# A change to a kernel

A Trainium2 kernel in Tile for eight cores. Each change is traced through the code before it is run; then its result is given, and at the end why.

## The inputs

From the reference program:

~~~python
kernel_name = 'mk_early_fusion_d1_tok_img1024_r4_20f143'
~~~

The reference program's inputs, by name, type and shape, before any split over the cores:

~~~text
x: bfloat16 [16, 256, 64, 2]
txt: bfloat16 [16, 128, 256]
L0_tok_log_dt: bfloat16 [256]
L0_tok_inv_A_real: bfloat16 [256, 64]
L0_tok_A_imag: bfloat16 [256, 64]
L0_tok_B_ri: bfloat16 [256, 64, 2]
L0_attn_rby: bfloat16 [3]
L0_attn_Wq: bfloat16 [256, 256]
L0_attn_bq: bfloat16 [256]
L0_attn_Wk: bfloat16 [256, 256]
L0_attn_bk: bfloat16 [256]
L0_attn_Wv: bfloat16 [256, 256]
L0_attn_bv: bfloat16 [256]
L0_attn_Wo: bfloat16 [256, 256]
L0_attn_bo: bfloat16 [256]
L0_attn_ln_gamma: bfloat16 [256]
L0_attn_ln_beta: bfloat16 [256]
L0_ffn_shared_up: bfloat16 [2, 128, 256]
L0_ffn_shared_down: bfloat16 [2, 256, 128]
L0_ffn_routed_up: bfloat16 [16, 128, 256]
L0_ffn_routed_down: bfloat16 [16, 256, 128]
L0_ffn_router_w: bfloat16 [16, 256]
~~~

## The kernel

This version passes the check below. Parts that the changes do not touch are left out, as marked.

~~~python
import math
from contextlib import nullcontext
import numpy as np
import concourse.bass as bass
import concourse.tile as tile
from concourse import mybir
from concourse.masks import make_identity
F32 = mybir.dt.float32
BF = mybir.dt.bfloat16
ACT = mybir.ActivationFunctionType
ALU = mybir.AluOpType
AX = mybir.AxisListType
ALL = ("core_a", "core_b", "hbm")
GROUPS = [list(range(8))]
S = 384
def input_shard_spec():
    return {
        "x": (None, ALL, None, None),
        "txt": (ALL, None, None),
        "L0_tok_log_dt": (ALL,),
        "L0_tok_inv_A_real": (ALL, None),
        "L0_tok_A_imag": (ALL, None),
        "L0_tok_B_ri": (ALL, None, None),
    }
def _pos_table():
    pos = np.zeros((128, 3), np.float64)
    p = np.arange(128)
    pos[:, 0] = 2 * p
    pos[:, 1] = 2 * p + 1
    pos[:, 2] = 256 + p
    i_even = np.arange(0, 256, 2, dtype=np.float64)
    den = np.power(10000.0, 2.0 * i_even / 256)
    t = pos[:, :, None] / den[None, None, :] / (2 * math.pi)
    return t.astype(np.float32)
MROW = np.zeros((128, 4), np.float32)
# ... lines 36 to 39 left out
def kernel(tc, ins, outs):
    nc = tc.nc
    out = outs[0]
    with (
        tc.sbuf_pool(name="const", bufs=1) as cp,
        tc.sbuf_pool(name="small", bufs=6) as sp,
        tc.psum_pool(name="ps", bufs=2) as pp,
    ):
        with tc.sbuf_pool(name="early", bufs=1) as ep:
            st = _early(tc, nc, ins, cp, ep, pp)
        with tc.sbuf_pool(name="work", bufs=2, reuse_waits="tile") as wp:
            _late(tc, nc, out, cp, sp, wp, pp, st)
def _early(tc, nc, ins, cp, ep, pp):
    V, A, G, T = nc.vector, nc.scalar, nc.gpsimd, nc.tensor
    def ps2(dtype=F32):
        if dtype == F32:
            return pp.tile([128, 2, 512], F32, tag="s", name="pss")
        return pp.tile([128, 2, 1024], BF, tag="s", name="psz")
    def psc(dtype=F32):
        if dtype == F32:
            return pp.tile([128, 512], F32, tag="c", name="psc")
        return pp.tile([128, 1024], BF, tag="c", name="psd")
    def ps(dtype=F32):
        if dtype == F32:
            return pp.tile([128, 512], F32, tag="a", name="psa")
        return pp.tile([128, 1024], BF, tag="a", name="psb")
    idb = cp.tile([128, 128], BF, name="idb")
    make_identity(nc, idb[:])
    prm = ep.tile([16, 2, 128], BF, name="prm")
    nc.sync.dma_start(out=prm[:, 0, :], in_=ins["L0_tok_inv_A_real"][:, :].rearrange("(g h) n -> g (h n)", h=2))
    ldt = ep.tile([16, 2], BF, name="ldt")
    nc.sync.dma_start(out=ldt[:], in_=ins["L0_tok_log_dt"][:].rearrange("(g h) -> g h", h=2))
    nc.sync.dma_start(out=prm[:, 1, :], in_=ins["L0_tok_A_imag"][:, :].rearrange("(g h) n -> g (h n)", h=2))
    bri = ep.tile([16, 128, 2], BF, name="bri")
    nc.sync.dma_start(out=bri[:], in_=ins["L0_tok_B_ri"][:, :, :].rearrange("(g h) n r -> g (h n) r", h=2))
    rby = cp.tile([128, 3], BF, name="rby")
    nc.sync.dma_start(out=rby[:], in_=ins["L0_attn_rby"][:].partition_broadcast(128))
    ctn = ep.tile([128, 4, 128], BF, name="ctn")
    nc.sync.dma_start(out=ctn[:], in_=ins["x"][:, :, :, :].rearrange("c (m f) n r -> (c m) f (n r)", f=4))
    t0 = ep.tile([128, 3, 128], F32, name="t0")
    post = nc.inline_tensor(_pos_table(), name="postab")
    nc.sync.dma_start(out=t0[:], in_=post[:, :, :])
    wrm = cp.tile([1, 2], F32, name="wrm")
# ... lines 83 to 85 left out
    for nm in ("Wq", "Wk", "Wv", "Wo"):
        w = ep.tile([128, 2, 256], BF, name="n" + nm)
        nc.sync.dma_start(out=w[:], in_=ins["L0_attn_" + nm][:, :].rearrange("(o p) i -> p o i", p=128))
        wn[nm] = w
    bqn = ep.tile([8, 32], BF, name="bqn")
    nc.sync.dma_start(out=bqn[:], in_=ins["L0_attn_bq"][:].rearrange("(o d) -> o d", o=8))
    msk = cp.tile([128, 4], F32, name="msk")
    mskd = nc.inline_tensor(MROW, name="mskd")
    nc.sync.dma_start(out=msk[:], in_=mskd[:, :])
    txt = cp.tile([128, 2, 256], BF, name="txt")
    nc.sync.dma_start(out=txt[:], in_=ins["txt"][:, :, :].rearrange("b p d -> p b d"))
    bc = {}
    for nm in ("bv", "bo", "ln_gamma", "ln_beta"):
        w = cp.tile([128, 256], BF, name="c" + nm)
        nc.sync.dma_start(out=w[:], in_=ins["L0_attn_" + nm][:].partition_broadcast(128))
        bc[nm] = w
    rwn = ep.tile([16, 256], BF, name="rwn")
    nc.sync.dma_start(out=rwn[:], in_=ins["L0_ffn_router_w"][:, :])
    wbuf = cp.tile([128, 9216], BF, name="wbuf")
# ... lines 105 to 113 left out
    scl = cp.tile([128, 8], F32, name="scl")
# ... lines 115 to 117 left out
    ang = ep.tile([128, 3, 256], F32, name="ang")
    pe = cp.tile([128, 3, 256], F32, name="pe")
    ldb = ep.tile([16, 2, 64], BF, name="ldb")
# ... lines 121 to 126 left out
    ex = ep.tile([128, 2, 16], F32, name="ex")
    A.activation(ex[:], pv[:, 0:2, :], ACT.Exp)
    B2 = ep.tile([128, 2, 16], F32, name="B2")
# ... lines 130 to 133 left out
    BIG = 12582912.0
    G.tensor_scalar(pe[:], ang[:], BIG, BIG, ALU.add, ALU.subtract)
    G.tensor_sub(ang[:], ang[:], pe[:])
    P = ep.tile([128, 2, 17, 16], F32, name="P")
    U = ep.tile([128, 2, 16], F32, name="U")
    sq = ep.tile([128, 2, 16], F32, name="sq")
# ... lines 140 to 155 left out
    ct = ep.tile([128, 16, 2, 16], BF, name="ct")
# ... lines 157 to 162 left out
    Yb = ep.tile([128, 16, 2, 2, 4, 16], BF, name="Yb")
    G1 = ep.tile([128, 4, 16], F32, name="G1")
    G2 = ep.tile([128, 4, 2, 16], F32, name="G2")
    def products(eng, a, t):
        if t == 0:
            in1 = G1[:, a, :].unsqueeze(2).unsqueeze(3).to_broadcast([128, 16, 2, 16])
        else:
            in1 = G2[:, a].rearrange("p r g -> p g r").unsqueeze(3).to_broadcast([128, 16, 2, 16])
        return eng.tensor_mul(Yb[:, :, t, :, a, :], ct[:], in1)
# ... lines 172 to 176 left out
    Pb = ep.tile([128, 2, 64, 16], BF, name="Pb")
    V.memset(Pb[:, 0, 0:1, :], 1.0)
    V.memset(Pb[:, 1, 0:1, :], 0.0)
    m1 = ep.tile([128, 2, 16, 16], F32, name="m1")
    m2 = ep.tile([128, 2, 16, 16], F32, name="m2")
    def level(k):
        n = 1 << k
        src = P[:, :, 1 : n + 1, :]
        zr = P[:, 0:1, n : n + 1, :].to_broadcast([128, 2, n, 16])
        zi = P[:, 1:2, n : n + 1, :].to_broadcast([128, 2, n, 16])
        V.tensor_mul(m1[:, :, 0:n, :], src, zr)
        V.tensor_mul(m2[:, :, 0:n, :], src, zi)
        dst = (P if n < 16 else Pb)[:, :, n + 1 : 2 * n + 1, :]
        V.tensor_sub(dst[:, 0], m1[:, 0, 0:n, :], m2[:, 1, 0:n, :])
        V.tensor_add(dst[:, 1], m1[:, 1, 0:n, :], m2[:, 0, 0:n, :])
# ... lines 192 to 194 left out
    pebo = cp.tile([128, 3, 256], F32, name="pebo")
    upT = cp.tile([128, 18, 2, 128], BF, name="upT")
    dnT = cp.tile([128, 18, 256], BF, name="dnT")
    def expert_weights(e0, eng=None):
        cpy = A.copy if eng is None else eng.tensor_copy
        for src, dst in ((upn, upT), (dnn, dnT)):
# ... lines 201 to 216 left out
    ZZ = ep.tile([128, 4, 2, 16], F32, name="ZZ")
    zt = ep.tile([128, 2, 3, 2, 16], F32, name="zt")
    def zsq(o, z):
        q = zt[:, 0, 0]
        V.tensor_mul(q, z, z)
        V.scalar_tensor_tensor(o[:, 1, :], z[:, 0, :], 2.0, z[:, 1, :], ALU.mult, ALU.mult)
        V.tensor_sub(o[:, 0, :], q[:, 0, :], q[:, 1, :])
    def zmul(o, z, w, n):
        a, b_ = zt[:, 0, 0:n], zt[:, 1, 0:n]
        V.tensor_mul(a, z, w[:, 0:1, :].unsqueeze(1).to_broadcast([128, n, 2, 16]))
        V.tensor_mul(b_, z, w[:, 1:2, :].unsqueeze(1).to_broadcast([128, n, 2, 16]))
        V.tensor_sub(o[0], a[:, :, 0, :], b_[:, :, 1, :])
        V.tensor_add(o[1], a[:, :, 1, :], b_[:, :, 0, :])
# ... lines 230 to 235 left out
    z32 = ep.tile([128, 2, 16], BF, name="z32")
    V.tensor_copy(z32[:], ZZ[:, 0])
    level(4)
    b1 = ep.tile([128, 2, 31, 16], BF, name="b1")
    b2 = ep.tile([128, 2, 31, 16], BF, name="b2")
# ... lines 241 to 250 left out
    Ks = [ep.tile([128, 16, 64], BF, name="Ks%d" % h) for h in range(2)]
# ... lines 252 to 285 left out
    hk = cp.tile([128, 2, 2, 256], BF, name="hk")
# ... lines 287 to 298 left out
    with tc.issue_after(last.ins):
        V.tensor_scalar(scl[:, 1:2], rby[:, 0:1], 0.1, 1.0, ALU.mult, ALU.add)
        V.tensor_scalar(scl[:, 4:5], rby[:, 1:2], 1e-6, 1e-5, ALU.mult, ALU.add)
        V.scalar_tensor_tensor(scl[:, 2:3], rby[:, 1:2], 0.05, scl[:, 1:2], ALU.mult, ALU.add)
        V.scalar_tensor_tensor(scl[:, 3:4], rby[:, 2:3], 0.05, scl[:, 1:2], ALU.mult, ALU.add)
        V.scalar_tensor_tensor(scl[:, 2:3], rby[:, 2:3], 0.15, scl[:, 2:3], ALU.mult, ALU.add)
        V.tensor_scalar(scl[:, 5:6], rby[:, 2:3], 0.1 * math.sin(2.0 * math.pi * 0.5), 1.0, ALU.mult, ALU.add)
        V.tensor_scalar(scl[:, 2:3], scl[:, 2:3], 0.25, None, ALU.mult)
    gam = cp.tile([128, 256], F32, name="gam")
    wT = {}
    for nm in ("Wk", "Wq"):
        w = cp.tile([128, 2, 16, 32], BF, name="t" + nm)
        if nm == "Wk":
            V.memset(w[:], 0.0)
        p = ps(BF)
        for o in range(2):
            for i in range(2):
                T.transpose(p[:, i * 256 + o * 128 : i * 256 + o * 128 + 128], wn[nm][:, o, i * 128 : i * 128 + 128], idb[:])
        for i in range(2):
            pv = p[:, i * 256 : i * 256 + 256].rearrange("p (h d) -> p h d", d=16)
            A.copy(w[:, i, :, 0:16], pv)
            if nm == "Wq":
                A.copy(w[:, i, :, 16:32], pv)
        wT[nm] = w
    for nm in ("Wv", "Wo"):
        w = cp.tile([128, 2, 256], BF, name="t" + nm)
        p = ps(BF)
        for o in range(2):
            for i in range(2):
                T.transpose(p[:, i * 256 + o * 128 : i * 256 + o * 128 + 128], wn[nm][:, o, i * 128 : i * 128 + 128], idb[:])
        A.copy(w[:].rearrange("p i o -> p (i o)"), p[:, 0:512])
        wT[nm] = w
    bq2 = ep.tile([8, 2, 2, 16], BF, name="bq2")
    G.tensor_copy(bq2[:], bqn[:].rearrange("o (h d) -> o h d", h=2).unsqueeze(2).to_broadcast([8, 2, 2, 16]))
    bcol = cp.tile([128, 4], F32, name="bcol")
    p = ps(BF)
    for u in range(2):
        T.transpose(p[64 * u : 64 * u + 64, 0:8], bq2[:].rearrange("o h r d -> o (h r d)"), idb[0:8, 0:8])
    for u in range(2):
        V.tensor_copy(bcol[64 * u : 64 * u + 64, :], p[64 * u : 64 * u + 64, u:8:2])
    onesb = cp.tile([128, 128], BF, name="onesb")
    V.memset(onesb[:], 1.0)
    hpw = cp.tile([128, 4], F32, name="hpw")
    G.memset(hpw[:, 0:3], -0.5)
    G.memset(hpw[:, 3:4], 0.5)
    wsq = ep.tile([128, 512], F32, name="wsq")
    wac = ep.tile([128, 1], F32, name="wac")
    wab = ep.tile([128, 1], BF, name="wab")
    cc1 = cp.tile([128, 1], F32, name="cc1")
    with tc.issue_after(ksq.ins):
        A.activation(wsq[:], wn["Wk"][:].rearrange("p o i -> p (o i)"), ACT.Square, accum_out=wac[:])
    V.tensor_scalar(wab[:], wac[:], 1.0 / 256.0, None, ALU.mult)
    p = ps()
    T.matmul(p[:, 0:1], lhsT=onesb[:], rhs=wab[:], start=True, stop=True)
    V.tensor_copy(cc1[:], p[:, 0:1])
    G.tensor_tensor(cc1[:], cc1[:], hpw[:, 3:4], ALU.pow)
    G.tensor_tensor(cc1[:], cc1[:], msk[:, 1:2], ALU.mult)
    rw = cp.tile([128, 2, 16], BF, name="rw")
    p = ps(BF)
    for i in range(2):
        T.transpose(p[:, 16 * i : 16 * i + 16], rwn[:, 128 * i : 128 * i + 128], idb[0:16, 0:16])
    V.tensor_copy(rw[:].rearrange("p i e -> p (i e)"), p[:, 0:32])
    return dict(
        txt=txt, hk=hk, pe=pe, pebo=pebo, bc=bc, scl=scl, gam=gam, wT=wT, bcol=bcol, cc1=cc1, rw=rw, upn=upn, dnn=dnn, wbuf=wbuf,
        idb=idb, onesb=onesb, hpw=hpw, msk=msk, ps=ps, ps2=ps2, psc=psc, upT=upT, dnT=dnT, ksv=ksv, last=last,
    )
def _late(tc, nc, out, cp, sp, wp, pp, st_):
    V, A, G, T = nc.vector, nc.scalar, nc.gpsimd, nc.tensor
    txt, hk, pe, pebo, bc, scl, gam, wT, bcol, cc1, rw, upn, dnn, wbuf, idb, onesb, hpw, msk, ps, ps2, psc, upT, dnT, ksv, last = (
        st_[k]
        for k in "txt hk pe pebo bc scl gam wT bcol cc1 rw upn dnn wbuf idb onesb hpw msk ps ps2 psc upT dnT ksv last".split()
    )
    QT = [cp.tile([128, 4, S], BF, name="QT%d" % b) for b in range(2)]
    KT = [cp.tile([128, 4, S], BF, name="KT%d" % b) for b in range(2)]
    Vp = [cp.tile([128, 3, 16, 17], BF, name="Vp%d" % b) for b in range(2)]
    xr = [cp.tile([128, 3, 256], F32, name="xr%d" % b) for b in range(2)]
    hb = [cp.tile([128, 3, 256], F32, name="hb%d" % b) for b in range(2)]
    h2 = [cp.tile([128, 3, 256], F32, name="h2%d" % b) for b in range(2)]
    xb1 = [cp.tile([128, 3, 256], BF, name="xb1%d" % b) for b in range(2)]
    xT2 = [cp.tile([128, 2, S], BF, name="xT2%d" % b) for b in range(2)]
    osb = [cp.tile([128, 3, 256], BF, name="osb%d" % b) for b in range(2)]
    gB = [cp.tile([128, 16, S], BF, name="gB%d" % b) for b in range(2)]
    gd = [nc.dram_tensor("gd%d" % b, [16, S], BF) for b in range(2)]
    sums = cp.tile([128, 2, 3, 16], F32, name="sums")
    for b in range(2):
        V.memset(Vp[b][:, :, :, 16:17], 1.0)
    def stats(src, eps, nm):
        st = sp.tile([128, 6], F32, name="st" + nm)
        mv = sp.tile([128, 2], F32, name="mv" + nm)
        rs = sp.tile([128, 1], F32, name="rs" + nm)
        V.bn_stats(st[:], src)
        V.bn_aggr(mv[:], st[:])
        G.tensor_scalar(rs[:], mv[:, 1:2], eps, None, ALU.add)
        pw = G.tensor_tensor(rs[:], rs[:], hpw[:, 0:1], ALU.pow)
        return mv, rs, pw
    xss = {}
    def ln1(jobs, gate=None):
        n = len(jobs)
        srcs = [txt[:, b, :] if t == 2 else hk[:, b, t, :] for b, t in jobs]
        st = sp.tile([128, 2, 6], F32, name="st1")
        mv = sp.tile([128, 2, 2], F32, name="mv1")
        rs = sp.tile([128, 2], F32, name="rs1")
        nm = sp.tile([128, 2], F32, name="nm1")
        for k in range(n):
            first = V.bn_stats(st[:, k, :], srcs[k])
        for k in range(n):
            V.bn_aggr(mv[:, k, :], st[:, k, :])
        G.tensor_scalar(rs[:, 0:n], mv[:, 0:n, 1], 1e-5, None, ALU.add)
        pw = G.tensor_tensor(rs[:, 0:n], rs[:, 0:n], hpw[:, 0:n], ALU.pow)
        split = jobs[-1] == (0, 1)
        if split:
            V.scalar_tensor_tensor(nm[:, 1:2], mv[:, 1, 0:1], -1.0, rs[:, 1:2], ALU.mult, ALU.mult)
        with tc.issue_after(gate.ins) if gate is not None else nullcontext():
            for k, (b, t) in enumerate(jobs):
                xs = sp.tile([128, 256], F32, name="xs")
                if split and k == 1:
                    A.activation(xs[:], srcs[k], ACT.Identity, scale=rs[:, k : k + 1], bias=nm[:, k : k + 1])
                else:
                    V.tensor_scalar(xs[:], srcs[k], mv[:, k, 0:1], rs[:, k : k + 1], ALU.subtract, ALU.mult)
                V.tensor_add(xb1[b][:, t, :], xs[:], pe[:, t, :])
                xss[b, t] = (xs, srcs[k])
        return first, pw
    def ln1_rest(b, t):
        xs, src = xss[b, t]
        G.tensor_add(xr[b][:, t, :], xs[:], pebo[:, t, :])
        G.tensor_add(hb[b][:, t, :], src, bc["ln_beta"][:])
    xme = []
    def qkv(b):
        if b == 1:
            yield
            yield
            yield
            yield
        xT = wp.tile([128, 2, S], BF, name="xT")
        xmb = wp.tile([128, 2], BF, name="xmb")
        xp = [ps(BF), ps(BF)]
        for t in (2, 0, 1):
            for i in range(2):
                T.transpose(xp[i][:, t * 128 : t * 128 + 128], xb1[b][:, t, i * 128 : i * 128 + 128], idb[:])
        if b == 0:
            A.copy(xT[:, 0, :], xp[0][:, 0:S])
        else:
            V.tensor_copy(xT[:, 0, :], xp[0][:, 0:S])
        V.tensor_copy(xT[:, 1, :], xp[1][:, 0:S])
        xmp = ps()
        for i in range(2):
            for k, t in enumerate((2, 0, 1)):
                T.matmul(
                    xmp[:, i : i + 1],
                    lhsT=xb1[b][:, t, i * 128 : i * 128 + 128],
                    rhs=onesb[:, 0:1],
                    start=(i == 0 and k == 0),
                    stop=(k == 2),
                    skip_group_check=True,
                )
        V.tensor_scalar(xmb[:], xmp[:, 0:2], -1.0 / S, None, ALU.mult)
        kbp = ps()
        for g in range(4):
            for i in range(2):
                T.matmul(
                    kbp[:, g : g + 1],
                    lhsT=wT["Wk"][:, i, 4 * g : 4 * g + 4, :].rearrange("p h d -> p (h d)"),
                    rhs=xmb[:, i : i + 1],
                    start=(g == 0 and i == 0),
                    stop=(i == 1),
                    skip_group_check=True,
                )
        kbs = wp.tile([128, 4], F32, name="kbs")
        V.tensor_scalar(kbs[:], kbp[:, 0:4], cc1[:], scl[:, 2:3], ALU.add, ALU.mult)
        def proj(nm, g, p):
            for i in range(2):
                T.matmul(
                    p,
                    lhsT=wT[nm][:, i, 4 * g : 4 * g + 4, :].rearrange("p h d -> p (h d)"),
                    rhs=xT[:, i, :],
                    start=(i == 0),
                    stop=(i == 1),
                )
        def qev(g, p):
            return V.tensor_scalar(QT[b][:, g, :], p, bcol[:, g : g + 1], msk[:, 0:1], ALU.add, ALU.max)
        if b == 0:
            for g in (0, 2):
                for k in range(2):
                    pq = ps2()[:, 0, 0:S] if g == 0 else ps()[:, 0:S]
                    proj("Wq", g + k, pq)
                    xme.append(qev(g + k, pq))
                    pk_ = psc()[:, 0:S]
                    proj("Wk", g + k, pk_)
                    if g == 0:
                        A.activation(KT[b][:, k, :], pk_, ACT.Identity, scale=scl[:, 2:3], bias=kbs[:, k : k + 1])
                    else:
                        V.tensor_scalar(KT[b][:, g + k, :], pk_, scl[:, 2:3], kbs[:, g + k : g + k + 1], ALU.mult, ALU.add)
                if g == 0:
                    yield
        else:
            for g in range(4):
                yield
                pk_ = ps()[:, 0:S]
                proj("Wk", g, pk_)
                V.tensor_scalar(KT[b][:, g, :], pk_, scl[:, 2:3], kbs[:, g : g + 1], ALU.mult, ALU.add)
                yield
                pq_ = ps()[:, 0:S]
                proj("Wq", g, pq_)
                qev(g, pq_)
        for t0, t1 in ((0, 2), (2, 3)):
            if b == 1:
                yield
            n = t1 - t0
            p = ps() if b == 1 else psc()
            for t in range(t0, t1):
                for i in range(2):
                    T.matmul(
                        p[:, (t - t0) * 256 : (t - t0) * 256 + 256],
                        lhsT=xT[:, i, t * 128 : t * 128 + 128],
                        rhs=wT["Wv"][:, i, :],
                        start=(t == t0 and i == 0),
                        stop=(i == 1),
                        skip_group_check=True,
                    )
            V.scalar_tensor_tensor(
                Vp[b][:, t0:t1, :, 0:16],
                p[:, 0 : n * 256].rearrange("p (t h d) -> p t h d", t=n, d=16),
                scl[:, 5:6],
                bc["bv"][:].rearrange("p (h d) -> p h d", d=16).unsqueeze(1).to_broadcast([128, n, 16, 16]),
                ALU.mult,
                ALU.add,
            )
    def true_max(b):
        V.tensor_scalar(KT[b][:], KT[b][:], msk[:, 2:3], msk[:, 3:4], ALU.mult, ALU.add)
        mx = wp.tile([128, 3, 16], F32, name="mx", bufs=1)
        for t in range(3):
            for hp in range(8):
                sp = ps2()
                for d in range(2):
                    h = hp * 2 + d
                    g, j = h // 4, h % 4
                    T.matmul(
                        sp[:, d, 0:S],
                        lhsT=QT[b][32 * j : 32 * j + 16, g, t * 128 : t * 128 + 128],
                        rhs=KT[b][32 * j : 32 * j + 16, g, :],
                        start=True,
                        stop=True,
                    )
                V.reduce_max(mx[:, t, 2 * hp : 2 * hp + 2], sp[:, :, 0:S], axis=AX.X)
        ng = wp.tile([128, 3, 16], BF, name="ng", bufs=1)
        V.tensor_copy(ng[:], mx[:])
        np_ = ps(BF)
        for t in range(3):
            T.transpose(np_[0:16, t * 128 : t * 128 + 128], ng[:, t, :], idb[:])
        ngT = wp.tile([16, S], BF, name="ngT", bufs=1)
        V.tensor_copy(ngT[:], np_[0:16, 0:S])
        for g in range(4):
            nc.sync.dma_start(out=QT[b][16:128:32, g, :], in_=ngT[4 * g : 4 * g + 4, :])
    def attn(b, exact=False, hooks=(), fill=iter(()), second=None):
        nr = 17 if exact else 32
        if exact:
            true_max(b)
        acc = {}
        def blocks(m, jp):
            for k in range(8):
                c, d = k // 2, k % 2
                g, t = divmod(4 * m + c, 3)
                yield c, d, g, 2 * jp + d, t
        def logits(q, m, jp):
            E = wp.tile([128, 2, 4, 128], BF, name="E", bufs=6)
            sp_ = ps2()
            for c, d, g, j, t in blocks(m, jp):
                T.matmul(
                    sp_[:, d, c * 128 : c * 128 + 128],
                    lhsT=KT[b][32 * j : 32 * j + nr, g, t * 128 : t * 128 + 128],
                    rhs=QT[b][32 * j : 32 * j + nr, g, q * 128 : q * 128 + 128],
                    start=True,
                    stop=True,
                    skip_group_check=True,
                )
            A.activation(E[:].rearrange("p d c k -> p d (c k)"), sp_[:], ACT.Exp)
            return E
        def values(q, m, jp, E):
            if m == 0 and jp == 0:
                acc[q] = psc()
            av = acc[q][:, 0:272].rearrange("p (h d) -> p h d", d=17)
            for c, d, g, j, t in blocks(m, jp):
                T.matmul(
                    av[:, 4 * g + j, :],
                    lhsT=E[:, d, c, :],
                    rhs=Vp[b][:, t, 4 * g + j, :],
                    start=(m == 0 and jp == 0 and c == 0 and d == 0),
                    stop=(t == 2),
                    skip_group_check=True,
                )
            if not exact:
                next(fill, None)
            if m == 2 and jp == 1:
                V.tensor_copy(sums[:, b, q, :], av[:, :, 16])
                rc = wp.tile([128, 16], F32, name="rc")
                V.reciprocal(rc[:], sums[:, b, q, :])
                O = wp.tile([128, 16, 16], BF, name="O")
                V.tensor_mul(O[:], av[:, :, 0:16], rc[:].unsqueeze(2).to_broadcast([128, 16, 16]))
                op = ps(BF)
                for u in range(2):
                    T.transpose(op[:, u * 128 : u * 128 + 128], O[:, 8 * u : 8 * u + 8, :].rearrange("p h d -> p (h d)"), idb[:])
                OT = wp.tile([128, 2, 128], BF, name="OT")
                V.tensor_copy(OT[:].rearrange("p u q -> p (u q)"), op[:, 0:256])
                post(b, q, OT)
        prev = None
        for q in range(3):
            for t in range(3):
                for hp in range(2):
                    E = logits(q, t, hp)
                    if second is not None and (q, t, hp) == (0, 0, 1):
                        second()
                    if prev is not None:
                        values(*prev)
                        if prev[1] == 2 and prev[2] == 1 and len(hooks) > prev[0]:
                            hooks[prev[0]]()
                    prev = (q, t, hp, E)
        values(*prev)
        if len(hooks) > 2:
            hooks[2]()
    def post(b, t, OT):
        p = ps()
        y = wp.tile([128, 256], F32, name="y", bufs=3)
        for i in range(2):
            T.matmul(p[:, 0:256], lhsT=OT[:, i, :], rhs=wT["Wo"][:, i, :], start=(i == 0), stop=(i == 1))
        V.tensor_add(y[:], p[:, 0:256], xr[b][:, t, :])
        mv, rs, _ = stats(y[:], scl[:, 4:5], "b")
        V.scalar_tensor_tensor(y[:], y[:], mv[:, 0:1], gam[:], ALU.subtract, ALU.mult)
        V.scalar_tensor_tensor(h2[b][:, t, :], y[:], rs[:], hb[b][:, t, :], ALU.mult, ALU.add)
        mv, rs, _ = stats(h2[b][:, t, :], 1e-5, "c")
        xc = wp.tile([128, 256], BF, name="xc")
        V.tensor_scalar(xc[:], h2[b][:, t, :], mv[:, 0:1], rs[:], ALU.subtract, ALU.mult)
        xp = ps(BF)
        for i in range(2):
            T.transpose(xp[:, i * 128 : i * 128 + 128], xc[:, i * 128 : i * 128 + 128], idb[:])
        V.tensor_copy(xT2[b][:, :, t * 128 : t * 128 + 128], xp[:, 0:256].rearrange("p (i q) -> p i q", i=2))
    def router(b, t0, t1):
        n = t1 - t0
        c0, c1 = t0 * 128, t1 * 128
        rp = ps()
        for t in range(n):
            for i in range(2):
                T.matmul(
                    rp[:, 16 * t : 16 * t + 16],
                    lhsT=xT2[b][:, i, c0 + t * 128 : c0 + t * 128 + 128],
                    rhs=rw[:, i, :],
                    start=(t == 0 and i == 0),
                    stop=(i == 1),
                    skip_group_check=True,
                )
        lg = wp.tile([128, 3, 20], F32, name="lg")
        V.memset(lg[:, :, 16:20], -3e38)
        V.tensor_copy(lg[:, 0:n, 0:16], rp[:, 0 : 16 * n].rearrange("p (t e) -> p t e", e=16))
        m8 = wp.tile([128, 3, 8], F32, name="m8")
        rep = wp.tile([128, 3, 20], F32, name="rep")
        ex = wp.tile([128, 3, 16], F32, name="ex")
        dn = wp.tile([128, 3, 16], F32, name="dn")
        rm = wp.tile([128, 3], F32, name="rm")
        gp = wp.tile([128, 3, 16], BF, name="gp")
        for t in range(n):
            V.max(m8[:, t, :], lg[:, t, 0:16])
        exn, dnn_ = ex[:, 0:n, :], dn[:, 0:n, :]
        V.tensor_sub(exn, lg[:, 0:n, 0:16], m8[:, 0:n, 0:1].to_broadcast([128, n, 16]))
        A.activation(exn, exn, ACT.Tanh, scale=0.5)
        V.memset(m8[:, 0:n, 4:8], -3e38)
        for t in range(n):
            V.match_replace(rep[:, t, :], m8[:, t, :], lg[:, t, :], 3e38)
        V.tensor_tensor(rep[:, 0:n, 0:16], rep[:, 0:n, 0:16], lg[:, 0:n, 0:16], ALU.not_equal)
        V.tensor_scalar(dnn_, exn, -1.0, 1.0, ALU.mult, ALU.add)
        V.reciprocal(dnn_, dnn_)
        V.scalar_tensor_tensor(exn, exn, 1.0, dnn_, ALU.add, ALU.mult)
        V.reduce_sum(rm[:, 0:n], exn, axis=AX.X)
        V.tensor_mul(exn, exn, rep[:, 0:n, 0:16])
        V.reciprocal(rm[:, 0:n], rm[:, 0:n])
        V.tensor_mul(gp[:, 0:n, :], exn, rm[:, 0:n].unsqueeze(2).to_broadcast([128, n, 16]))
        gtp = ps(BF)
        for t in range(n):
            T.transpose(gtp[0:16, t * 128 : t * 128 + 128], gp[:, t, :], idb[:])
        gT = wp.tile([16, S], BF, name="gT")
        V.tensor_copy(gT[:, c0:c1], gtp[0:16, 0 : n * 128])
        nc.sync.dma_start(out=gd[b][:, c0:c1], in_=gT[:, c0:c1])
        nc.sync.dma_start(out=gB[b][:, :, c0:c1], in_=gd[b][:, c0:c1].partition_broadcast(128))
    U = wbuf[:, 0:6912].rearrange("p (e f) -> p e f", f=S)
    def up0():
        for e in range(18):
            p = ps()
            for d in range(2):
                T.matmul(p[:, 0:S], lhsT=upT[:, e, d, :], rhs=xT2[0][:, d, :], start=(d == 0), stop=(d == 1))
            V.tensor_copy(U[:, e, :], p[:, 0:S])
            yield
    def moe0():
        fo = [psc(), psc()]
        for e in range(0, 18, 3):
            ac = wp.tile([128, 3, S], BF, name="ac0", bufs=3)
# ... lines 692 to 694 left out
            for i in range(3):
                for t in range(3):
                    T.matmul(
                        fo[t // 2][:, (t % 2) * 256 : (t % 2) * 256 + 256],
                        lhsT=ac[:, i, t * 128 : t * 128 + 128],
                        rhs=dnT[:, e + i, :],
                        start=(e == 0 and i == 0 and t % 2 == 0),
                        stop=(e + i == 17),
                        skip_group_check=True,
                    )
        for t in range(3):
            V.tensor_add(osb[0][:, t, :], fo[t // 2][:, (t % 2) * 256 : (t % 2) * 256 + 256], h2[0][:, t, :])
    def moe(b, t0, t1):
        n = (t1 - t0) * 128
        c0, c1 = t0 * 128, t1 * 128
        per = {384: 2, 256: 4, 128: 8}[n]
        fo = [psc() for _ in range((t1 - t0 + 1) // 2)]
        for e in range(0, 18, per):
            k = min(per, 18 - e)
            u = ps2()
            for i in range(k):
                if per == 2:
                    o = u[:, i, 0:S]
                else:
                    o = u[:].rearrange("p a f -> p (a f)")[:, i * n : i * n + n]
                for d in range(2):
                    T.matmul(o, lhsT=upT[:, e + i, d, :], rhs=xT2[b][:, d, c0:c1], start=(d == 0), stop=(d == 1), skip_group_check=True)
            ac = wp.tile([128, 1024], BF, name="ac", bufs=4)
            av = ac[:, 0 : k * n].rearrange("p (k c) -> p k c", c=n)
            if per == 2:
                A.activation(av, u[:, :, 0:S], ACT.Gelu)
            else:
                A.activation(ac[:, 0 : k * n], u[:].rearrange("p a f -> p (a f)")[:, 0 : k * n], ACT.Gelu)
            i0 = max(0, 2 - e)
            if i0 < k:
                V.tensor_mul(av[:, i0:k], av[:, i0:k], gB[b][:, e + i0 - 2 : e + k - 2, c0:c1])
            for i in range(k):
                for t in range(t1 - t0):
                    T.matmul(
                        fo[t // 2][:, (t % 2) * 256 : (t % 2) * 256 + 256],
                        lhsT=av[:, i, t * 128 : t * 128 + 128],
                        rhs=dnT[:, e + i, :],
                        start=(e == 0 and i == 0 and t % 2 == 0),
                        stop=(e + i == 17),
                        skip_group_check=True,
                    )
        for t in range(t1 - t0):
            V.tensor_add(osb[b][:, t0 + t, :], fo[t // 2][:, (t % 2) * 256 : (t % 2) * 256 + 256], h2[b][:, t0 + t, :])
    def send(b, t0=0, t1=3):
        n = t1 - t0
        ev = wp.tile([128, 8, n * 256], BF, name="ev%d" % n, bufs=1)
        with tc.collective(replica_groups=GROUPS, shared_outs=[ev[:]], sems=1) as cc:
            cc.remote_dma_broadcast_einops(
                ev[:], osb[b][:, t0:t1, :].rearrange("p t f -> p (t f)"), remote_sem=cc.sems[0], repeat="R p f -> S p R f"
            )
            cc.wait_inc(cc.sems[0], 16, acquire=[ev[:]])
        ov = out[:, :, :].rearrange("(R c) s d -> c s R d", c=2)
        for t in range(t0, t1):
            k = (t - t0) * 256
            dst = ov[b, 256:384] if t == 2 else ov[b, t:256:2]
            nc.sync.dma_start(out=dst, in_=ev[:, :, k : k + 256])
    def flags():
        ok = wp.tile([128, 96], F32, name="ok")
        cnt = wp.tile([128, 1], F32, name="cnt")
        cntb = wp.tile([128, 2], BF, name="cntb")
        call = cp.tile([128, 8, 2], BF, name="call")
        fl = cp.tile([1, 1], mybir.dt.int32, name="fl")
        fs = cp.tile([1, 1], F32, name="fs")
        sm = sums[:].rearrange("p b q h -> p (b q h)")
        V.memset(cntb[:], 0.0)
        V.tensor_scalar(ok[:], sm, 1e-25, None, ALU.is_ge)
        V.scalar_tensor_tensor(ok[:], sm, 1e32, ok[:], ALU.is_le, ALU.mult)
        V.reduce_sum(cnt[:], ok[:], axis=AX.X)
        V.tensor_copy(cntb[:, 0:1], cnt[:])
        with tc.collective(replica_groups=GROUPS, shared_outs=[call[:]], sems=1) as cc:
            cc.remote_dma_broadcast_einops(call[:], cntb[:], remote_sem=cc.sems[0], repeat="R p f -> S p R f")
            cc.wait_inc(cc.sems[0], 16, acquire=[call[:]])
        p = ps()
        T.matmul(p[0:1, 0:16], lhsT=onesb[:, 0:1], rhs=call[:].rearrange("p r f -> p (r f)"), start=True, stop=True)
        V.reduce_sum(fs[:], p[0:1, 0:16], axis=AX.X)
        V.tensor_scalar(fl[:], fs[:], 8.0 * 128.0 * 96.0 - 0.5, None, ALU.is_lt)
        return fl
    with tc.issue_after(last.ins):
        ln1(((0, 2), (1, 2)), gate=ksv)
    first, pw0 = ln1(((0, 0), (0, 1)))
    with tc.issue_after(pw0.ins):
        G.tensor_scalar(gam[:], bc["ln_gamma"][:], scl[:, 3:4], None, ALU.mult)
        G.tensor_add(pebo[:], pe[:], bc["bo"][:].unsqueeze(1).to_broadcast([128, 3, 256]))
    with tc.issue_after(first.ins):
        p = ps2()
        for k in range(12):
            T.matmul(
                p[:, k % 2, :], lhsT=idb[:], rhs=upT[:, 0:2].rearrange("p e i f -> p (e i f)"), start=True, stop=True, skip_group_check=True
            )
    rest0 = qkv(0)
    next(rest0)
    def second():
        for _ in rest0:
            pass
        with tc.issue_after(xme[3].ins):
            _, pw1 = ln1(((1, 0), (1, 1)))
        with tc.issue_after(pw1.ins):
            for b in range(2):
                for t in range(3):
                    ln1_rest(b, t)
    fill0 = qkv(1)
    attn(0, hooks=(lambda: None, lambda: None, lambda: router(0, 0, 3)), fill=fill0, second=second)
    for _ in fill0:
        pass
    attn(1, hooks=(lambda: None, lambda: router(1, 0, 2), lambda: router(1, 2, 3)))
    fl = flags()
    moe(0, 0, 3)
    send(0)
# ... lines 808 to 811 left out
    rv = nc.values_load(fl[0:1, 0:1], min_val=0, max_val=1)
    with tc.If(rv > 0):
        for b in range(2):
            attn(b, exact=True)
            router(b, 0, 3)
            moe(b, 0, 3)
            send(b)
~~~

## The check

Each version is built for the chip and then run in the instruction-level simulator with its race detector on. The run must end, and the outputs must be finite and agree with the reference within bounds. A version can fail by a data race, a semaphore race, a deadlock, NaN or inf, wrong values, a read of memory that it has not written, or a refusal by the build. The simulator fills memory that was never written with NaN and refuses most reads of bytes that still belong to an earlier tile. Tile gives a tile its slot at its first write; tiles of one tag take their slots in the order in which the code first writes them, while other ready work may be reordered; a deadlock over slots is found when the kernel is built. The race detector takes semaphore waits and drains, with what follows from them, as order. Queue order serves between TensorE's matmuls and transposes, except in the row-tile case below; on another engine it does not order a compute instruction's write after an earlier compute instruction's read, whatever the distance. It also counts as data races, when nothing orders them, two engines on one PSUM bank and 32-partition quadrant, reads included; two matmuls from different row tiles of one tiling mode into one bank and quadrant; and two Pool instructions in which different Q7 cores both read or both write the same 16 partitions, the cores being counted from each operand's start partition. A wait on an engine's compute instruction covers its earlier compute instructions. Most reads of SBUF or PSUM bytes last written under another tensor's name are refused, padding included.

## Change 1, to the kernel above

~~~diff
--- before.py
+++ after.py
@@ -392,7 +392,7 @@
         pw = G.tensor_tensor(rs[:], rs[:], hpw[:, 0:1], ALU.pow)
         return mv, rs, pw
     xss = {}
-    def ln1(jobs, gate=None):
+    def ln1(jobs):
         n = len(jobs)
         srcs = [txt[:, b, :] if t == 2 else hk[:, b, t, :] for b, t in jobs]
         st = sp.tile([128, 2, 6], F32, name="st1")
@@ -408,7 +408,7 @@
         split = jobs[-1] == (0, 1)
         if split:
             V.scalar_tensor_tensor(nm[:, 1:2], mv[:, 1, 0:1], -1.0, rs[:, 1:2], ALU.mult, ALU.mult)
-        with tc.issue_after(gate.ins) if gate is not None else nullcontext():
+        def apply():
             for k, (b, t) in enumerate(jobs):
                 xs = sp.tile([128, 256], F32, name="xs")
                 if split and k == 1:
@@ -417,18 +417,13 @@
                     V.tensor_scalar(xs[:], srcs[k], mv[:, k, 0:1], rs[:, k : k + 1], ALU.subtract, ALU.mult)
                 V.tensor_add(xb1[b][:, t, :], xs[:], pe[:, t, :])
                 xss[b, t] = (xs, srcs[k])
-        return first, pw
+        return first, pw, apply
     def ln1_rest(b, t):
         xs, src = xss[b, t]
         G.tensor_add(xr[b][:, t, :], xs[:], pebo[:, t, :])
         G.tensor_add(hb[b][:, t, :], src, bc["ln_beta"][:])
     xme = []
     def qkv(b):
-        if b == 1:
-            yield
-            yield
-            yield
-            yield
         xT = wp.tile([128, 2, S], BF, name="xT")
         xmb = wp.tile([128, 2], BF, name="xmb")
         xp = [ps(BF), ps(BF)]
@@ -476,35 +471,10 @@
                 )
         def qev(g, p):
             return V.tensor_scalar(QT[b][:, g, :], p, bcol[:, g : g + 1], msk[:, 0:1], ALU.add, ALU.max)
-        if b == 0:
-            for g in (0, 2):
-                for k in range(2):
-                    pq = ps2()[:, 0, 0:S] if g == 0 else ps()[:, 0:S]
-                    proj("Wq", g + k, pq)
-                    xme.append(qev(g + k, pq))
-                    pk_ = psc()[:, 0:S]
-                    proj("Wk", g + k, pk_)
-                    if g == 0:
-                        A.activation(KT[b][:, k, :], pk_, ACT.Identity, scale=scl[:, 2:3], bias=kbs[:, k : k + 1])
-                    else:
-                        V.tensor_scalar(KT[b][:, g + k, :], pk_, scl[:, 2:3], kbs[:, g + k : g + k + 1], ALU.mult, ALU.add)
-                if g == 0:
-                    yield
-        else:
-            for g in range(4):
-                yield
-                pk_ = ps()[:, 0:S]
-                proj("Wk", g, pk_)
-                V.tensor_scalar(KT[b][:, g, :], pk_, scl[:, 2:3], kbs[:, g : g + 1], ALU.mult, ALU.add)
-                yield
-                pq_ = ps()[:, 0:S]
-                proj("Wq", g, pq_)
-                qev(g, pq_)
-        for t0, t1 in ((0, 2), (2, 3)):
-            if b == 1:
-                yield
+        def kev(g, p):
+            V.tensor_scalar(KT[b][:, g, :], p, scl[:, 2:3], kbs[:, g : g + 1], ALU.mult, ALU.add)
+        def vpr(t0, t1, p):
             n = t1 - t0
-            p = ps() if b == 1 else psc()
             for t in range(t0, t1):
                 for i in range(2):
                     T.matmul(
@@ -515,7 +485,7 @@
                         stop=(i == 1),
                         skip_group_check=True,
                     )
-            V.scalar_tensor_tensor(
+            return V.scalar_tensor_tensor(
                 Vp[b][:, t0:t1, :, 0:16],
                 p[:, 0 : n * 256].rearrange("p (t h d) -> p t h d", t=n, d=16),
                 scl[:, 5:6],
@@ -523,6 +493,37 @@
                 ALU.mult,
                 ALU.add,
             )
+        if b == 0:
+            for g in range(2):
+                pq = ps2()[:, 0, 0:S]
+                proj("Wq", g, pq)
+                qev(g, pq)
+                pk_ = psc()[:, 0:S]
+                proj("Wk", g, pk_)
+                A.activation(KT[b][:, g, :], pk_, ACT.Identity, scale=scl[:, 2:3], bias=kbs[:, g : g + 1])
+            yield
+            pq, pk_, p01, p2 = ps(), psc(), psc(), ps()
+            proj("Wq", 2, pq[:, 0:S])
+            qev(2, pq[:, 0:S])
+            proj("Wk", 2, pk_[:, 0:S])
+            kev(2, pk_[:, 0:S])
+            vpr(0, 2, p01)
+            xme.append(vpr(2, 3, p2))
+            for nm, ev in (("Wq", qev), ("Wk", kev)):
+                p = ps()[:, 0:S]
+                proj(nm, 3, p)
+                ev(3, p)
+        else:
+            for g in range(4):
+                for nm, ev in (("Wk", kev), ("Wq", qev)):
+                    yield
+                    p = ps()[:, 0:S]
+                    proj(nm, g, p)
+                    ev(g, p)
+            for t0, t1 in ((0, 2), (2, 3)):
+                yield
+                vpr(t0, t1, ps())
+        yield
     def true_max(b):
         V.tensor_scalar(KT[b][:], KT[b][:], msk[:, 2:3], msk[:, 3:4], ALU.mult, ALU.add)
         mx = wp.tile([128, 3, 16], F32, name="mx", bufs=1)
@@ -549,73 +550,56 @@
         V.tensor_copy(ngT[:], np_[0:16, 0:S])
         for g in range(4):
             nc.sync.dma_start(out=QT[b][16:128:32, g, :], in_=ngT[4 * g : 4 * g + 4, :])
-    def attn(b, exact=False, hooks=(), fill=iter(()), second=None):
-        nr = 17 if exact else 32
-        if exact:
-            true_max(b)
-        acc = {}
-        def blocks(m, jp):
-            for k in range(8):
-                c, d = k // 2, k % 2
-                g, t = divmod(4 * m + c, 3)
-                yield c, d, g, 2 * jp + d, t
-        def logits(q, m, jp):
-            E = wp.tile([128, 2, 4, 128], BF, name="E", bufs=6)
-            sp_ = ps2()
-            for c, d, g, j, t in blocks(m, jp):
-                T.matmul(
-                    sp_[:, d, c * 128 : c * 128 + 128],
-                    lhsT=KT[b][32 * j : 32 * j + nr, g, t * 128 : t * 128 + 128],
-                    rhs=QT[b][32 * j : 32 * j + nr, g, q * 128 : q * 128 + 128],
-                    start=True,
-                    stop=True,
-                    skip_group_check=True,
-                )
-            A.activation(E[:].rearrange("p d c k -> p d (c k)"), sp_[:], ACT.Exp)
-            return E
-        def values(q, m, jp, E):
-            if m == 0 and jp == 0:
-                acc[q] = psc()
-            av = acc[q][:, 0:272].rearrange("p (h d) -> p h d", d=17)
-            for c, d, g, j, t in blocks(m, jp):
-                T.matmul(
-                    av[:, 4 * g + j, :],
-                    lhsT=E[:, d, c, :],
-                    rhs=Vp[b][:, t, 4 * g + j, :],
-                    start=(m == 0 and jp == 0 and c == 0 and d == 0),
-                    stop=(t == 2),
-                    skip_group_check=True,
-                )
-            if not exact:
-                next(fill, None)
-            if m == 2 and jp == 1:
-                V.tensor_copy(sums[:, b, q, :], av[:, :, 16])
-                rc = wp.tile([128, 16], F32, name="rc")
-                V.reciprocal(rc[:], sums[:, b, q, :])
-                O = wp.tile([128, 16, 16], BF, name="O")
-                V.tensor_mul(O[:], av[:, :, 0:16], rc[:].unsqueeze(2).to_broadcast([128, 16, 16]))
-                op = ps(BF)
-                for u in range(2):
-                    T.transpose(op[:, u * 128 : u * 128 + 128], O[:, 8 * u : 8 * u + 8, :].rearrange("p h d -> p (h d)"), idb[:])
-                OT = wp.tile([128, 2, 128], BF, name="OT")
-                V.tensor_copy(OT[:].rearrange("p u q -> p (u q)"), op[:, 0:256])
-                post(b, q, OT)
-        prev = None
-        for q in range(3):
-            for t in range(3):
-                for hp in range(2):
-                    E = logits(q, t, hp)
-                    if second is not None and (q, t, hp) == (0, 0, 1):
-                        second()
-                    if prev is not None:
-                        values(*prev)
-                        if prev[1] == 2 and prev[2] == 1 and len(hooks) > prev[0]:
-                            hooks[prev[0]]()
-                    prev = (q, t, hp, E)
-        values(*prev)
-        if len(hooks) > 2:
-            hooks[2]()
-    def post(b, t, OT):
+    acc = {}
+    def blocks(m, jp):
+        for k in range(8):
+            c, d = k // 2, k % 2
+            g, t = divmod(4 * m + c, 3)
+            yield c, d, g, 2 * jp + d, t
+    def logits(b, q, m, jp, nr=32):
+        E = wp.tile([128, 2, 4, 128], BF, name="E", bufs=6)
+        sp_ = ps2()
+        for c, d, g, j, t in blocks(m, jp):
+            T.matmul(
+                sp_[:, d, c * 128 : c * 128 + 128],
+                lhsT=KT[b][32 * j : 32 * j + nr, g, t * 128 : t * 128 + 128],
+                rhs=QT[b][32 * j : 32 * j + nr, g, q * 128 : q * 128 + 128],
+                start=True,
+                stop=True,
+                skip_group_check=True,
+            )
+        A.activation(E[:].rearrange("p d c k -> p d (c k)"), sp_[:], ACT.Exp)
+        return E
+    def values(b, q, m, jp, E):
+        if m == 0 and jp == 0:
+            acc[b, q] = psc()
+        av = acc[b, q][:, 0:272].rearrange("p (h d) -> p h d", d=17)
+        for c, d, g, j, t in blocks(m, jp):
+            T.matmul(
+                av[:, 4 * g + j, :],
+                lhsT=E[:, d, c, :],
+                rhs=Vp[b][:, t, 4 * g + j, :],
+                start=(m == 0 and jp == 0 and c == 0 and d == 0),
+                stop=(t == 2),
+                skip_group_check=True,
+            )
+    def warm(b, q):
+        for _ in range(3):
+            T.matmul(acc[b, q][:, 272:512], lhsT=idb[:], rhs=QT[0][:, 0, 0:240], start=False, stop=True, skip_group_check=True)
+    def finish(b, t):
+        av = acc[b, t][:, 0:272].rearrange("p (h d) -> p h d", d=17)
+        V.tensor_copy(sums[:, b, t, :], av[:, :, 16])
+        rc = wp.tile([128, 16], F32, name="rc")
+        V.reciprocal(rc[:], sums[:, b, t, :])
+        O = wp.tile([128, 16, 16], BF, name="O")
+        V.tensor_mul(O[:], av[:, :, 0:16], rc[:].unsqueeze(2).to_broadcast([128, 16, 16]))
+        yield
+        op = ps(BF)
+        for u in range(2):
+            T.transpose(op[:, u * 128 : u * 128 + 128], O[:, 8 * u : 8 * u + 8, :].rearrange("p h d -> p (h d)"), idb[:])
+        OT = wp.tile([128, 2, 128], BF, name="OT")
+        V.tensor_copy(OT[:].rearrange("p u q -> p (u q)"), op[:, 0:256])
+        yield
         p = ps()
         y = wp.tile([128, 256], F32, name="y", bufs=3)
         for i in range(2):
@@ -627,10 +611,50 @@
         mv, rs, _ = stats(h2[b][:, t, :], 1e-5, "c")
         xc = wp.tile([128, 256], BF, name="xc")
         V.tensor_scalar(xc[:], h2[b][:, t, :], mv[:, 0:1], rs[:], ALU.subtract, ALU.mult)
+        yield
         xp = ps(BF)
         for i in range(2):
             T.transpose(xp[:, i * 128 : i * 128 + 128], xc[:, i * 128 : i * 128 + 128], idb[:])
         V.tensor_copy(xT2[b][:, :, t * 128 : t * 128 + 128], xp[:, 0:256].rearrange("p (i q) -> p i q", i=2))
+        yield
+        if (b, t) in ((0, 2), (1, 1), (1, 2)):
+            router(b, {(0, 2): 0, (1, 1): 0, (1, 2): 2}[b, t], t + 1)
+    def attn_exact(b):
+        true_max(b)
+        for q in range(3):
+            for m in range(3):
+                for jp in range(2):
+                    values(b, q, m, jp, logits(b, q, m, jp, 17))
+            for _ in finish(b, q):
+                pass
+    def attn(second, fill):
+        units = [(b, q, m, jp) for b in range(2) for q in range(3) for m in range(3) for jp in range(2)]
+        plan = {}
+        prev = None
+        for n, u in enumerate(units + [None]):
+            if u is not None:
+                E = logits(*u)
+            if n == 1:
+                second()
+            if prev is not None:
+                values(*prev)
+            todo = plan.pop(n, [])
+            if prev is not None and prev[2:4] == (2, 1):
+                gen = finish(*prev[0:2])
+                next(gen)
+                if u is not None:
+                    for d in (1, 2, 6, 7):
+                        plan.setdefault(n + d, []).append(gen)
+                else:
+                    todo = sum((plan[k] for k in sorted(plan)), []) + [gen] * 4
+            for gen in todo:
+                next(gen, None)
+            if n >= 2 and u is not None and next(fill, 0) is None:
+                pass
+            elif n >= 2 and u is not None:
+                warm(*prev[0:2])
+            if u is not None:
+                prev = (*u, E)
     def router(b, t0, t1):
         n = t1 - t0
         c0, c1 = t0 * 128, t1 * 128
@@ -775,9 +799,13 @@
         V.tensor_scalar(fl[:], fs[:], 8.0 * 128.0 * 96.0 - 0.5, None, ALU.is_lt)
         return fl
     with tc.issue_after(last.ins):
-        ln1(((0, 2), (1, 2)), gate=ksv)
-    first, pw0 = ln1(((0, 0), (0, 1)))
-    with tc.issue_after(pw0.ins):
+        apply2 = ln1(((0, 2), (1, 2)))[2]
+    with tc.issue_after(ksv.ins):
+        apply2()
+    first, _, apply0 = ln1(((0, 0), (0, 1)))
+    apply0()
+    _, pw1, apply1 = ln1(((1, 0), (1, 1)))
+    with tc.issue_after(pw1.ins):
         G.tensor_scalar(gam[:], bc["ln_gamma"][:], scl[:, 3:4], None, ALU.mult)
         G.tensor_add(pebo[:], pe[:], bc["bo"][:].unsqueeze(1).to_broadcast([128, 3, 256]))
     with tc.issue_after(first.ins):
@@ -791,17 +819,12 @@
     def second():
         for _ in rest0:
             pass
-        with tc.issue_after(xme[3].ins):
-            _, pw1 = ln1(((1, 0), (1, 1)))
-        with tc.issue_after(pw1.ins):
+        with tc.issue_after(xme[0].ins):
+            apply1()
             for b in range(2):
                 for t in range(3):
                     ln1_rest(b, t)
-    fill0 = qkv(1)
-    attn(0, hooks=(lambda: None, lambda: None, lambda: router(0, 0, 3)), fill=fill0, second=second)
-    for _ in fill0:
-        pass
-    attn(1, hooks=(lambda: None, lambda: router(1, 0, 2), lambda: router(1, 2, 3)))
+    attn(second, qkv(1))
     fl = flags()
     moe(0, 0, 3)
     send(0)
@@ -812,7 +835,6 @@
     rv = nc.values_load(fl[0:1, 0:1], min_val=0, max_val=1)
     with tc.If(rv > 0):
         for b in range(2):
-            attn(b, exact=True)
-            router(b, 0, 3)
+            attn_exact(b)
             moe(b, 0, 3)
             send(b)
~~~

### Trace

1. Hunks in order.
- `ln1` loses `gate`. Its normalising part becomes a closure `apply`, returned third. Touches `st1`, `mv1`, `rs1`, `nm1`, `xs` (6 slots each), `xb1`.
- `qkv` loses four leading yields for b=1, gains `kev`, `vpr` and a final yield. For b=0 the tail is reordered over PSUM tags "a" and "c".
- `attn` becomes `logits`, `values`, `warm`, `finish`, `attn_exact` and a scheduler `attn(second, fill)` over 36 units. `post` becomes stages of `finish`, and `router` is called from its last stage.
- Top level: `apply2`, `apply0`, `apply1`; `gam`/`pebo` after `pw1`; `xme[0]` replaces `xme[3]`; one call `attn(second, qkv(1))`.
- The `If` body calls `attn_exact(b)` without its own `router`.

2. `ln1` closures. Do six live `xs` tiles fit? Jobs are (0,2),(1,2),(0,0),(0,1),(1,0),(1,1), so six tiles for `bufs=6`. `ln1_rest` reads each through `xss`, and no seventh is made. `mv1`, `rs1` and `st1` have three uses for six slots. `nm[:, 1:2]` is written only when `split`, and read only under `split and k == 1`. This closes.

3. Are `pebo` and `gam` written before use? `G.tensor_add(pebo...)` is traced at top level. `ln1_rest` is traced in `second()`, later. `pw1` comes from the third `ln1`, traced before both, so the added edges all point backwards and form no cycle. `xme[0]` is the V instruction returned by `vpr(2, 3, p2)`. It exists once `for _ in rest0` has run, and the block is entered after that loop.

4. qkv(0) tail. `pq, pk_, p01, p2 = ps(), psc(), psc(), ps()`: first writes are pq (a), pk_ (c), p01 (c), p2 (a), then two more "a" tiles. Each is evacuated right after its matmuls. Could "c" be full? `acc[0, 0] = psc()` is first written in `values` at n=1, after `second()`. No tile needs a slot held by a later one. `vpr` clears the bank with `start=(t == t0 and i == 0)`, and the other 256 columns then find clear bits and overwrite, as the Trainium skill's PSUM page states. This closes.

5. Do the first logits see their operands? Units 0 and 1 have m=0, giving (g,t) = (0,0),(0,1),(0,2),(1,0). KT and QT for g=0,1 are written before the first yield. Unit 2 has m=1, with g=1,2. g=2 is written in `second()` at n=1. Unit 4 needs g=2,3, also done. `Vp[0]` is written in `second()` before `values` of unit 0.

6. Fill. For b=1 the yields number 8 + 2 + 1 = 11, consumed at n=2..12. The n=2 call runs the transposes of `xb1[1]`, written by `apply1()` at n=1 and by `apply2()`. The n=12 call runs `vpr(2, 3)` and stops at the final yield. From n=13 `next(fill, 0)` gives 0, and `warm` runs. Unit 18 (b=1) is issued at n=18, so QT[1], KT[1] and Vp[1] are complete.

7. `warm`. It adds `idb` times `QT[0][:, 0, 0:240]` to `acc[b, q][:, 272:512]` with `start=False`. Are the bits defined? At n=13 the pair is (0,2), whose first `values` matmul, in the same call, had `start=True` and cleared the whole bank. The first warm matmul overwrites, and later ones add. No reader takes columns 272 and up. K is 128 in both, so no row tiles mix. After the final unit of a q, V reads the bank in `finish`, then warm writes it. Dependency tracking keeps two engines on one bank apart. Operands are bf16 in SBUF and 240 fp32 columns fit. This closes.

8. Row tiles in `logits`. Bank d of a "s" slot gets j = 2jp+d. Slots alternate with n and jp alternates too. Between two uses of a slot lies the ACT Exp that reads the whole tile, on which the next matmul waits. This closes.

9. `finish` stages. S1 ends after O, S2 after OT, S3 after `xc`, S4 after `xT2`; S5 is the router call. So five `next` calls are needed. For (0,0): values of unit 5 at n=6, `next(gen)` gives S1, the plan has n=7, 8, 12, 13, which gives S2..S5. For (0,2): S1 at 18, then 19, 20, 24, 25, with `router(0, 0, 3)` at 25. No PSUM tile is held over a yield. O, OT and xc have two slots, and consecutive q are six steps apart. All good for these.

10. End of the plan. For (1,1): unit 29 is prev at n=30. S1 there; plan gets 31, 32, 36, 37. At n=31 S2, at n=32 S3. At n=36, u is None. First `todo = plan.pop(n, [])` removes key 36 and gives [gen11]. Is this list kept? The branch then runs `todo = sum((plan[k] for k in sorted(plan)), []) + [gen] * 4`. This is an assignment, not an addition, and key 36 is already gone. The remaining plan is {37: [gen11]}. So todo = [gen11, gen12, gen12, gen12, gen12].

11. Run it: gen11 advances once, S4, writing `xT2[1]` columns 128:256, and stops at the yield before the router test. gen12 had S1, then runs S2..S5, with `router(1, 2, 3)`. gen11's S5, `router(1, 0, 2)`, is never issued. (1,0) finished at n=24, 25, 26, 30, 31, but calls no router, as it is not in the tuple.

12. Who else writes `gB[1][:, :, 0:256]`? Only `router` writes gB, through the DMA from `gd[b]`. For b=1 in the normal path it covers c0:c1 = 256:384 only. The moe calls for b=1 lie in lines left out, partly; but output rows for b=1 need expert gates, and `moe` does `V.tensor_mul(av..., gB[b][:, ..., c0:c1])`. The exact path under `If` comes afterwards and runs only on a raised flag.

13. What do the bytes hold? `gB1` is a single-slot tile of the const pool, which is open from the start and encloses the early and work pools, so its bytes are not shared with theirs. They were never written: NaN fill. The product with Gelu output is NaN, goes through `fo` into `osb[1]`, and to `out`. The tile as a whole has a writer (columns 256:384), so slot assignment goes through and nothing in the printed code blocks the build.

14. Exact path: `finish` of (0,2) calls router(0,0,3); (1,1) and (1,2) call theirs, as the loop exhausts each generator. Fine.

15. Weighing: the fault of steps 10 to 13 is certain on every schedule, since it is a missing instruction. No race, slot cycle or operand fault was found before it. The bytes were never written by any tile rather than left by another one, so the failure should surface as NaN in the b=1 gating; reporting as an unwritten read is the near alternative.

Verdict before the run: it produces NaN or inf (chance of passing: 3 in 100).

### Result

The version read memory that it had not written, or went out of bounds.

~~~text
concourse.bass_interp.WorkerFailure: Worker process crashed during simulation: 1 (exit code 1), 2 (exit code 1), 3 (exit code 1), 4 (exit code 1), 5 (exit code 1), 6 (exit code 1), 8 (exit code 1)
Worker 1 raised RuntimeError: Attempt to read data for sbuf tensor gB1_641 (id: 87) accessed memory that's uninitialized
(The other workers' errors are in this exception's `raised`, and on stderr.)
~~~

## Trying a fix

Steps 10 to 13 found this fault. The message's `gB1` is the tile whose columns 0:256 only the lost `router(1, 0, 2)` would fill; worker 1 was refused a read of them. A repair can keep the list already popped for key 36, and the assignment to `todo` is the place for that.

~~~diff
--- before.py
+++ after.py
@@ -647,5 +647,5 @@
                         plan.setdefault(n + d, []).append(gen)
                 else:
-                    todo = sum((plan[k] for k in sorted(plan)), []) + [gen] * 4
+                    todo = todo + sum((plan[k] for k in sorted(plan)), []) + [gen] * 4
             for gen in todo:
                 next(gen, None)
~~~

At n=36 the list becomes the generator of (1, 1) twice, then that of (1, 2) four times. Both reach their fifth stage, so `router(1, 0, 2)` and `router(1, 2, 3)` together fill all 384 columns of `gB[1]`. The added call uses existing tags with two slots and holds no PSUM tile over a yield, so space does not grow. The remaining risk is a fault in the late phase that the crash hid, in `moe` for b=1, `flags` or the sends. Chance of passing: 90 in 100.

The patched version passed the check.

The pass confirms that keeping the popped entry suffices; the patched version was not run on a chip. The patch cures the fault and gives up no part of the change. By the code, the assignment is not the only place: leaving key 36 in `plan` until the final branch has taken its sum, and not overwriting that sum afterwards, would serve too (not run). "only the lost `router(1, 0, 2)`" holds before the `If`: `attn_exact(1)` calls it too. That the refused read was of columns 0:256 rests on a left-out `moe` call, so it is likely.

## Why change 1 failed

The deciding rule, no read of memory that the version has not written, comes from the check and the message. Before the change nothing was queued: `attn(1, ...)` called `router(1, 0, 2)` straight from its second hook, so no list had to carry the call through the last trip. A chip would likely be harmed too (not run): if the left-out lines call `moe` for those columns, as is likely, the gated Gelu outputs for the first 256 columns of b = 1 would be multiplied by stale SBUF bytes.

The trace in hindsight. The cause was found, but the manner of failure was forecast wrongly. Steps 10 and 11 decided it, and they hold, as does the count of 11 yields in step 6.

Step 13 is false in "The product with Gelu output is NaN": the simulator stopped at the read of `gB1_641`, so no product was formed and none went on through `fo` to `out`. Step 15 is false in "the failure should surface as NaN": the run reported an uninitialized read, which that step kept only as "the near alternative".

The result settles that the build accepts a tile with only columns 256:384 written on this path. Step 12 rested on the left-out `moe` call for b = 1. The patched version passed, so no second fault lay behind the first one under this check.

To carry over. When straight calls become generators advanced from a schedule, count each generator's advances through the final trip, and check that the flush list holds the entries due on that trip as well as the later ones. In this run the read of a tile written only in part was refused as uninitialized, before any NaN could spread.
